# A change to a kernel

A Trainium2 kernel in raw Bass. Each change is traced through the code before it is run; then its result is given, and at the end why.

## The inputs

From the reference program:

~~~python
kernel_name = 'mk_xattn_seq_d4_seqx_r4_0c6d8c'
~~~

The reference program's inputs, by name, type and shape:

~~~text
x: float32 [2, 1024, 256]
ctx_1024: float32 [2, 77, 256]
mask_1xS2_bf0: bool [1, 77]
L0_xattn_norm1_scale: float32 [256]
L0_xattn_norm2_scale: float32 [256]
L0_xattn_Wq: float32 [256, 256]
L0_xattn_bq: float32 [256]
L0_xattn_Wk: float32 [256, 256]
L0_xattn_bk: float32 [256]
L0_xattn_Wv: float32 [256, 256]
L0_xattn_bv: float32 [256]
L0_xattn_Wz: float32 [256, 256]
L0_xattn_bz: float32 [256]
L0_xattn_Wgz: float32 [256, 256]
L0_xattn_bgz: float32 [256]
L0_xattn_Wgh: float32 [256, 256]
L0_xattn_bgh: float32 [256]
L0_xattn_Wg1: float32 [256, 64]
L0_xattn_bg1: float32 [64]
L0_xattn_Wg2: float32 [64, 256]
L0_xattn_bg2: float32 [256]
L0_xattn_Wgc1: float32 [256, 64]
L0_xattn_bgc1: float32 [64]
L0_xattn_Wgc2: float32 [64, 256]
L0_xattn_bgc2: float32 [256]
L0_xattn_Awq: float32 [256, 256]
L0_xattn_abq: float32 [256]
L0_xattn_Awk: float32 [256, 256]
L0_xattn_abk: float32 [256]
L0_xattn_Awv: float32 [256, 256]
L0_xattn_abv: float32 [256]
L0_xattn_Awo: float32 [256, 256]
L0_xattn_abo: float32 [256]
L0_xattn_Wf1: float32 [256, 1024]
L0_xattn_bf1: float32 [1024]
L0_xattn_Wf2: float32 [1024, 256]
L0_xattn_bf2: float32 [256]
L1_xattn_norm1_w: float32 [256]
L1_xattn_norm1_b: float32 [256]
L1_xattn_norm2_w: float32 [256]
L1_xattn_norm2_b: float32 [256]
L1_xattn_norm3_w: float32 [256]
L1_xattn_norm3_b: float32 [256]
L1_xattn_gamma1: float32 [256]
L1_xattn_gamma2: float32 [256]
L1_xattn_fc1_w: float32 [4, 256]
L1_xattn_fc1_b: float32 [4]
L1_xattn_fc2_w: float32 [256, 4]
L1_xattn_fc2_b: float32 [256]
L2_xattn_Wq: float32 [256, 256]
L2_xattn_bq: float32 [256]
L2_xattn_Wk: float32 [256, 256]
L2_xattn_bk: float32 [256]
L2_xattn_Wv: float32 [256, 256]
L2_xattn_bv: float32 [256]
L2_xattn_Wo: float32 [256, 256]
L2_xattn_ln_gamma: float32 [256]
L2_xattn_ln_beta: float32 [256]
L3_xattn_m_norm_w: float32 [256]
L3_xattn_in_proj_w: float32 [256, 1288]
L3_xattn_conv_w: float32 [768, 4]
L3_xattn_conv_b: float32 [768]
L3_xattn_dt_bias: float32 [8]
L3_xattn_A_log: float32 [8]
L3_xattn_D_skip: float32 [8]
L3_xattn_gnorm_w: float32 [512]
L3_xattn_out_proj_w: float32 [512, 256]
L3_xattn_ca_ln_w: float32 [256]
L3_xattn_ca_ln_b: float32 [256]
L3_xattn_Wq: float32 [256, 256]
L3_xattn_Wk: float32 [256, 256]
L3_xattn_Wv: float32 [256, 256]
L3_xattn_Wo: float32 [256, 256]
~~~

## The kernel

This version passes the check below. Parts that the changes do not touch are left out, as marked.

~~~python
from contextlib import ExitStack
import numpy as np
import concourse.bass as bass
from concourse import mybir
F32 = mybir.dt.float32
BF16 = mybir.dt.bfloat16
I32 = mybir.dt.int32
U8 = mybir.dt.uint8
ALU = mybir.AluOpType
ACT = mybir.ActivationFunctionType
AX = mybir.AxisListType
P = 128
B, S, D, M = 2, 1024, 256, 77
DC = D // P
T = 512
J = S // T
SUB = T // P
MP = 96
SLOTS = 8
HALF = 4 * M
FF = 1024
DQ = D // 4
DI, DS, HM, PD = 512, 128, 8, 64
XBC = (DI + 2 * DS) // P
TAPS = 4
HEADS0, HEADS2, HEADS3 = 8, 16, 8
SWEEPS_BF, SWEEPS_F = 3, 3
FALLBACK_TEST = ALU.is_lt
TOL = 2.0 ** -19
# ... lines 30 to 54 left out
CONST = {"ident": (0, 128), "mean": (128, 256), "last": (256, 384), "m32": (384, 388), "m16": (388, 396),
         "future": (396, 524), "ones": (524, 652), "eps6": (652, 653), "eps5": (653, 654), "den": (654, 660)}
NCONST = 660
# ... lines 58 to 60 left out
    def put(name, v):
        c[:, CONST[name][0]:CONST[name][1]] = v
# ... lines 63 to 72 left out
    rows = np.zeros((8, HM * P + T), np.float32)
# ... lines 74 to 76 left out
def xattn_stack_kernel(nc, xT, ctxT, mask, vecs, m0, m1, m2, rows6, consts, rowconsts, outT):
    vcol, nvec, mats, sizes = layout()
    with ExitStack() as ctx:
        def sb(name, shape, dt=F32):
            return ctx.enter_context(nc.sbuf_tensor(name, shape, dt))
        sems = {}
        SHARED = (
# ... lines 84 to 99 left out
        before, home = {}, {}
        for group in SHARED:
            n = 0
            for name, comes in group:
                before[name], home[name] = n, "_".join(g[0] for g in group)
                n += comes
        STARTED = {"vector": ("opg", "x1", "utok", "x3", "x4", "y", "xh"), "scalar": ("yy",), "gpsimd": ("u5x", "u6x", "wx")}
        for names in STARTED.values():
            for name in names:
                before[name] = 1
        def begin(eng, engine):
            for name in STARTED[engine]:
                eng.sem_inc(sem(name), 1)
        def sem(name):
            name = home.get(name, name)
            if name not in sems:
                sems[name] = ctx.enter_context(nc.semaphore(name))
            return sems[name]
        def after(name, n):
            return sem(name), n + before.get(name, 0)
        X = sb("X", [P, DC, B, S])
        CX = sb("CX", [P, DC, B * M])
        CN = sb("CN", [P, NCONST])
        RC = sb("RC", [8, HM * P + T])
        VC = sb("VC", [P, nvec])
        WA = sb("WA", [P, sizes[0]])
        WB = sb("WB", [P, sizes[2]])
        R6 = WA[0:6, sizes[1]:sizes[1] + 5 * D].rearrange("p (a n) -> p a n", a=5)
        KB = sb("KB", [P, B, 2, 2 * HALF])
        VB = sb("VB", [P, B, 2, 6, P])
        VS = sb("VS", [M, B, D])
        CB = sb("CB", [P, 32])
        MX = sb("MX", [P, B, 2, SLOTS])
        RS = sb("RS", [P, B, 2, SLOTS])
        ARENA = 26640
        AR = sb("AR", [P, ARENA])
        ps = ctx.enter_context(nc.psum_tensor("ps", [P, 8, 512], F32))
        def cn(name, rows=P):
            return CN[0:rows, CONST[name][0]:CONST[name][1]]
        def v(name, k=0):
            return VC[:, vcol[name][0] + k:vcol[name][0] + k + 1]
        def w(name, chunks):
            which, lo, hi = mats[name]
            return (WA, WA, WB)[which][:, lo:hi].rearrange("p (c n) -> p c n", c=chunks)
        class Carver:
            def __init__(self, at=0):
                self.at = at
            def take(self, *shape, parts=P):
                n = int(np.prod(shape))
                a = AR[0:parts, self.at:self.at + n]
                self.at += n
                assert self.at <= ARENA, self.at
                if len(shape) == 1:
                    return a
                names = "abcdef"[:len(shape)]
                pat = "p (" + " ".join(names) + ") -> p " + " ".join(names)
                return a.rearrange(pat, **{k: s for k, s in zip(names[:-1], shape[:-1])})
        c1 = Carver()
        XN = c1.take(DC, B, S)
        H = c1.take(DC, B, J, T + 1)
        lower = c1.at
        Z = c1.take(DC, B, S)
        ZG = c1.take(DC, B, S)
        OPG = c1.take(DC, B, S)
        sweeps_at = c1.at
        UG = [[c1.take(T) for _ in range(DC)] for _ in range(B)]
        GZ = [[c1.take(T) for _ in range(DC)] for _ in range(B)]
        AA = [[c1.take(T) for _ in range(DC)] for _ in range(B)]
        HB = VB[:, :, :, :, :].rearrange("p a b c d -> p (a b c d)")[:, 0:DC * B * J * (T + 2) // 2].bitcast(BF16).rearrange(
            "p (c b j s) -> p c b j s", c=DC, b=B, j=J)
        WGB = KB[:, :, :, :].rearrange("p a b c -> p (a b c)")[:, 0:DC * D // 2].bitcast(BF16).rearrange(
            "p (c n) -> p c n", c=DC)
        OKC = sb("OKC", [P, 8])
        TOT = sb("TOT", [1, 4])
        FLAG = sb("FLAG", [1, 4], I32)
        UX = sb("UX", [P, 4, DC, B])
        c1b = Carver(sweeps_at)
        SQ = [c1b.take(DC, T) for _ in range(B)]
        RT = [c1b.take(T) for _ in range(B)]
        GG = [c1b.take(T) for _ in range(B)]
        c1c = Carver(DC * B * S)
        GB = [c1c.take(DC, T) for _ in range(B)]
        assert c1c.at <= lower
        c3 = Carver(lower)
        QS = [c3.take(DC, T) for _ in range(B)]
        PT = [c3.take(6, T) for _ in range(B)]
        ST = [c3.take(DC, T) for _ in range(B)]
        PR = [[c3.take(SLOTS, MP) for _ in range(2)] for _ in range(B)]
        XC = [c3.take(DC, T) for _ in range(B)]
        RTB = [c3.take(T) for _ in range(B)]
        FH = [[QS[b][:, k, :] if k < 2 else PT[b][:, k - 2, :] for k in range(8)] for b in range(B)]
        c4 = Carver(c3.at)
        NX = c4.take(DC, B * M)
        NXS = c4.take(DC, B * M)
        NF = c4.take(B, 4)
        FT6 = c4.take(DC, 6)
        ET6 = c4.take(DC, 6)
        UT = c4.take(B, SUB * J, 8)
        MN = c4.take(B, SUB * J)
        c4r = Carver(0)
        F6C = c4r.take(D)
        E6 = c4r.take(D)
        E1 = c4r.take(D)
        C1 = c4r.take(D)
        G6 = c4r.take(64)
        GS = c4r.take(64)
        U5 = c4r.take(B, S)
        UU = c4r.take(B, S)
        YY = c4r.take(B, S)
        assert c4r.at <= lower
        PE1 = [[PT[b][:, k, :] for k in range(4)] for b in range(B)]
        U5S = [PT[b][:, 4, :] for b in range(B)]
        U6S = [PT[b][:, 5, :] for b in range(B)]
        WU = [ST[b][:, 0, :] for b in range(B)]
        RM = [ST[b][:, 1, :] for b in range(B)]
        c7 = Carver(0)
        XBW = XBC * (T + TAPS - 1)
        xb = [c7.take(XBW) for _ in range(B)]
        XB = [a.rearrange("p (c n) -> p c n", c=XBC) for a in xb]
        CV = [c7.take(XBC, T) for _ in range(B)]
        ZS = [c7.take(SUB, DI) for _ in range(B)]
        LAM = [c7.take(T) for _ in range(B)]
        ROWS = [c7.take(T) for _ in range(B)]
        LNG = [c7.take(T) for _ in range(B)]
        RB = [c7.take(HM, P) for _ in range(B)]
        BT = [c7.take(224) for _ in range(B)]
        STATE = [c7.take(DI) for _ in range(B)]
        HIST = [c7.take(XBC, TAPS - 1) for _ in range(B)]
        XN3 = [c7.take(DC, T) for _ in range(B)]
        SSQ = c7.take(B, SUB)
        SSR = c7.take(B, SUB)
        EEN = c7.take(B, HM)
        SQ7 = [CV[b][:, 0:2, :] for b in range(B)]
        RT7 = [CV[b][:, 2, :] for b in range(B)]
        ET = [ZS[b][:, 0, :] for b in range(B)]
        DTV = [ZS[b][:, 1, :] for b in range(B)]
        DM = [xb[b][:, 0:1024].rearrange("p (h n) -> p h n", h=HM) for b in range(B)]
        XTK = [xb[b][:, 1024:1536] for b in range(B)]
        DTX = [xb[b][:, 1536:2048] for b in range(B)]
        WX = [xb[b][:, 2048:2560] for b in range(B)]
        SE = [xb[b][:, 2560:3072] for b in range(B)]
        TOT6 = sb("TOT6", [6, 2])
        MKU = sb("MKU", [P, -(-M // 4)], I32)
        KEEP = sb("KEEP", [P, M])
        NEG = sb("NEG", [P, M])
        class Chain:
            PER = 160
            def __init__(self, eng, name):
                self.eng, self.sem, self.base, self.n, self.j = eng, sem(name), 0, 0, 0
            def link(self, ins):
                self.n += 1
                ins.then_inc(self.sem, 1)
                self.eng.wait_ge(self.sem, self.j * self.PER + (self.base + self.n))
            def enter(self, j):
                self.base += self.n
                self.n, self.j = 0, j
            def turn(self):
                assert self.n < self.PER, self.n
                self.eng.sem_inc(self.sem, self.PER - self.n)
            def leave(self, trips):
                self.base += self.PER * trips
                self.n, self.j = 0, 0
        def mm(out, lhsT, rhs, first=True, last=True):
            return nc.tensor.matmul(out, lhsT, rhs, start=first, stop=last)
        def nk(j, per, k):
            return j * per + (k + 1)
        def n2(j, b):
            return nk(j, B, b)
        def tj(j):
            return bass.ds(j * T, T)
        def feat(w_, c, mo):
            return w_[:, c, mo * P:(mo + 1) * P]
        def bc(a, n, axis):
            a = a.unsqueeze(axis)
            shape = list(a.shape)
            shape[axis] = n
            return a.broadcast_to(shape)
        def bank(b, k):
            return ps[:, 4 * b + k, :]
        BS = range(B)
        vidx = {"CQb": 0, "gcb": 2, "zgb": 3, "xob": 5, "q3b": 7, "A": 9}
        def cb(name, k=0):
            return CB[:, vidx[name] + k:vidx[name] + k + 1]
        CQ = w("WqT", 2)
        CG = w("WkT", 2)
        NORMS = {"r1": 0, "r2": B * J, "cn": 2 * B * J, "l1": 2 * B * J + 1, "x3": 3 * B * J + 1, "r3": 4 * B * J + 1, "l3": 5 * B * J + 1}
        CENTRED = {"cn": 0, "l1": 1, "x3": B * J + 1, "l3": 2 * B * J + 1}
        LAYER = {"a0": 0, "a2": 1, "a3": 2}
        STEPS = {"a0": 0, "a2": 8 * J, "a3": 24 * J}
        CHUNKS = {"a0": 0, "a2": 4 * J, "a3": 8 * J}
        def norm_pe(pe, p, j, src, sq, mean, width=T, bs=BS):
            if mean:
                for b in bs:
                    pe.wait_ge(*after("norm_sum", CENTRED[p] + nk(j, len(bs), b)))
                    mm(bank(b, 0)[:, 0:width], cn("mean"), sq[b][:, 0, 0:width]).then_inc(sem("norm_mean"), 1)
            for b in bs:
                pe.wait_ge(*after("norm_sqs", NORMS[p] + nk(j, len(bs), b)))
                mm(bank(b, 1)[:, 0:width], cn("mean"), sq[b][:, 0, 0:width]).then_inc(sem("norm_ms"), 1)
        def norm_act(act, p, j, src, sq, rt, eps, mean, xc=None, width=T, bs=BS):
            for b in bs:
                if mean:
                    act.wait_ge(*after("norm_xc", CENTRED[p] + nk(j, len(bs), b)))
                nc.scalar.activation(sq[b][:, :, 0:width], xc[b][:, :, 0:width] if mean else src(b), ACT.Square).then_inc(sem("norm_sq"), 1)
            for b in bs:
                act.wait_ge(*after("norm_ms", NORMS[p] + nk(j, len(bs), b)))
                nc.scalar.activation(rt[b][:, 0:width], bank(b, 1)[:, 0:width], ACT.Sqrt, bias=cn(eps)).then_inc(sem("norm_rt"), 1)
        def norm_dve(dve, ch, p, j, src, sq, rt, out, mean, xc=None, width=T, bs=BS):
            if mean:
                for b in bs:
                    nc.vector.tensor_tensor(sq[b][:, 0, 0:width], src(b)[:, 0], src(b)[:, 1], ALU.add).then_inc(sem("norm_sum"), 1)
                for b in bs:
                    dve.wait_ge(*after("norm_mean", CENTRED[p] + nk(j, len(bs), b)))
                    nc.vector.tensor_tensor(xc[b][:, :, 0:width], src(b), bc(bank(b, 0)[:, 0:width], DC, 1), ALU.subtract).then_inc(sem("norm_xc"), 1)
            for b in bs:
                dve.wait_ge(*after("norm_sq", NORMS[p] + nk(j, len(bs), b)))
                nc.vector.tensor_tensor(sq[b][:, 0, 0:width], sq[b][:, 0, 0:width], sq[b][:, 1, 0:width], ALU.add).then_inc(sem("norm_sqs"), 1)
            for b in bs:
                dve.wait_ge(*after("norm_rt", NORMS[p] + nk(j, len(bs), b)))
                ch.link(nc.vector.reciprocal(rt[b][:, 0:width], rt[b][:, 0:width]))
                nc.vector.tensor_tensor(out(b), xc[b][:, :, 0:width] if mean else src(b), bc(rt[b][:, 0:width], DC, 1), ALU.mult).then_inc(sem("norm_xn"), 1)
        def prep_pe(pe, p, wk, wv):
            for g in range(2):
                for c in range(DC):
                    last = mm(ps[:, g, 0:B * M], feat(wk, c, g), CX[:, c, :], c == 0, c == DC - 1)
                last.then_inc(sem("kv_kp"), 1)
            for b in BS:
                for c in range(DC):
                    last = mm(ps[0:M, 2, b * D:(b + 1) * D], CX[:, c, b * M:(b + 1) * M], wv[:, c, :], c == 0, c == DC - 1)
            last.then_inc(sem("kv_vp"), 1)
        def prep_act(act, p):
            act.wait_ge(*after("kv_vp", LAYER[p] + 1))
            nc.scalar.activation(VS[:, :, :].rearrange("m b n -> m (b n)"), ps[0:M, 2, :], ACT.Copy).then_inc(sem("kv_vs"), 1)
        def prep_dve(dve, ch, p, bias, hg, masked=False):
            for g in range(2):
                dve.wait_ge(*after("kv_kp", 2 * LAYER[p] + g + 1))
                for b in BS:
                    out = KB[:, b, g, 0:hg * M].rearrange("p (h m) -> p h m", h=hg)
                    ins = nc.vector.scalar_tensor_tensor(out=out, in0=bc(ps[:, g, b * M:(b + 1) * M], hg, 1), scalar=v(bias, g) if bias else 0.0,
                                                         in1=bc(cn("m32" if hg == 4 else "m16"), M, 2), op0=ALU.add, op1=ALU.mult)
                    if masked:
                        ch.link(ins)
                        ins = nc.vector.tensor_tensor(out, out, bc(KEEP[:, :], hg, 1), ALU.mult)
                    ins.then_inc(sem("kv_kb"), 1)
        def prep_sp(sp, p, hg):
            sp.wait_ge(*after("kv_vz", LAYER[p] + 1))
            sp.wait_ge(*after("kv_vs", LAYER[p] + 1))
            width, n = P // hg, 0
            for h in range(hg):
                m = 0
                while m < M:
                    chunk, part = divmod(MP * h + m, P)
                    k = min(M - m, P - part)
                    for b in BS:
                        sp.dma_start(VB[part:part + k, b, :, chunk, h * width:(h + 1) * width],
                                     VS[m:m + k, b, :].rearrange("m (g n) -> m g n", g=2)[:, :, h * width:(h + 1) * width]
                                     ).then_inc(sem("kv_vb"), 16)
                        n += 1
                    m += k
            return n
        def pieces(hg):
            return B * sum(1 + ((MP * h) // P != (MP * h + M - 1) // P) for h in range(hg))
        def steps(units):
            return [(u, s, b) for u in range(units) for s in range(SUB) for b in BS]
# ... lines 363 to 389 left out
                        last = nc.tensor.transpose(bank(b, 2 + k // 4)[:, (k % 4) * P:(k % 4 + 1) * P], flat[:, k * P:(k + 1) * P], cn("ident"))
# ... lines 391 to 400 left out
        def ctx_at(units, k, b):
            return 2 * b + k if units == 1 else 2 * k + b
# ... lines 403 to 425 left out
        def attn_dve(dve, ch, p, j, units, masked=False):
# ... lines 427 to 456 left out
        def attn_pool(pool, p, j, units):
            seq = steps(units)
            per = len(seq)
            for n, (u, s, b) in enumerate(seq):
                k = (n // 2) % 2
                pr = PR[b][k][:, :, 0:M]
                pool.wait_ge(*after("att_ri", STEPS[p] + nk(j, per, n)))
                nc.gpsimd.tensor_tensor(pr, pr, bc(RS[:, b, k, :], M, 2), ALU.mult).then_inc(sem("att_pn"), 1)
        def lin_pe(pe, sig, j, wname_or_ap, rhs, order, ready=None):
            for b in BS:
                if ready is not None:
                    ready(b)
                for mo in range(DC):
                    for c in range(DC):
                        last = mm(bank(b, order[mo]), feat(wname_or_ap, c, mo), rhs(b, c), c == 0, c == DC - 1)
                    last.then_inc(sem(sig), 1)
        block = ctx.enter_context(nc.Block())
        def xs(b, j):
            return X[:, :, b, tj(j)]
        def cx_src(b):
            return CX[:, :, :]
        @block.sync
        def _(sp):
            sp.dma_start(VC[:, :], vecs).then_inc(sem("ld_vec"), 16)
            sp.dma_start(CN[:, :], consts).then_inc(sem("ld_cn"), 16)
            sp.dma_start(CX[:, :, :].rearrange("p c n -> p (c n)"), ctxT).then_inc(sem("ld_cx"), 16)
            a, z_ = mats["WqT"][1], mats["Awo"][2]
            sp.dma_start(WA[:, a:z_], m0[:, a:z_]).then_inc(sem("ld_w0"), 16)
            sp.dma_start(WA[:, 0:a], m0[:, 0:a]).then_inc(sem("ld_kv0"), 16)
            sp.dma_start(WA[:, z_:sizes[0]], m0[:, z_:sizes[0]]).then_inc(sem("ld_ffn"), 16)
            sp.dma_start(RC[:, :], rowconsts).then_inc(sem("ld_rc"), 16)
            sp.dma_start(WB[:, :], m2).then_inc(sem("ld_w12"), 16)
            sp.dma_start(MKU[:, :], mask.broadcast_to([P, -(-M // 4)])).then_inc(sem("ld_mask"), 16)
            prep_sp(sp, "a0", 4)
            sp.wait_ge(*after("x1", B * J))
            sp.dma_start(WA[0:6, sizes[1]:sizes[1] + 5 * D], rows6).then_inc(sem("ld_r6"), 16)
            sp.dma_start(WA[:, 0:sizes[1]], m1).then_inc(sem("ld_w3"), 16)
            prep_sp(sp, "a2", 8)
            prep_sp(sp, "a3", 4)
            with sp.Fori(0, J) as j:
                for b in BS:
                    sp.wait_ge(*after("y", n2(j, b)))
                    sp.dma_start(outT[:, :, b, tj(j)], X[:, :, b, tj(j)]).then_inc(sem("st"), 16)
            sp.wait_ge(*after("st", 16 * B * J))
        @block.gpsimd
        def _(pool):
            begin(pool, "gpsimd")
            nc.gpsimd.dma_start(X[:, :, :, :].rearrange("p c b s -> p (c b s)"), xT).then_inc(sem("ld_x"), 16)
            def products(j):
                for q in range(2 * B):
                    jj, b = q // B, q % B
                    for mo in range(DC):
                        pool.wait_ge(*after("g", nk(j, 8, 2 * q + mo)))
                        nc.gpsimd.tensor_tensor(GZ[b][mo], UG[b][mo], Z[:, mo, b, jj * T:(jj + 1) * T], ALU.mult).then_inc(sem("gz"), 1)
# ... lines 511 to 513 left out
            pool.wait_ge(*after("decided", 1))
            nc.gpsimd.memset(VB[:, :, :, :, :].rearrange("p a b c d -> p (a b c d)"), 0.0).then_inc(sem("kv_vz"), 1)
            for b in BS:
                for k in range(2):
                    nc.gpsimd.memset(PR[b][k].rearrange("p h m -> p (h m)"), 0.0).then_inc(sem("pr0"), 1)
            with pool.Fori(0, J) as j:
                attn_pool(pool, "a0", j, 1)
            pool.wait_ge(*after("x1", B * J))
            nc.gpsimd.memset(VB[:, :, :, :, :].rearrange("p a b c d -> p (a b c d)"), 0.0).then_inc(sem("kv_vz"), 1)
            for t in (UU, YY):
                nc.gpsimd.memset(t[0:33].rearrange("p b s -> p (b s)"), 0.0).then_inc(sem("uy0"), 1)
            for t in (G6, GS):
                nc.gpsimd.memset(t[0:6], 0.0).then_inc(sem("g60"), 1)
            pool.wait_ge(*after("uy0", 2))
            pool.wait_ge(*after("g60", 2))
            nc.gpsimd.memset(YY[32:33].rearrange("p b s -> p (b s)"), 1.0).then_inc(sem("y1s"), 1)
            for b in BS:
                nc.gpsimd.memset(U5S[b][0:6], 1.0).then_inc(sem("us1"), 1)
                nc.gpsimd.memset(U6S[b][0:6], 1.0).then_inc(sem("us1"), 1)
            pool.wait_ge(*after("y1s", 1))
            pool.wait_ge(*after("us1", 4))
            with pool.Fori(0, J) as j:
                for b in BS:
                    pool.wait_ge(*after("f", nk(j, 4, 2 * b + 1)))
                    pool.wait_ge(*after("ld_x", 16))
                    nc.gpsimd.tensor_copy(X[:, :, b, tj(j)], QS[b]).then_inc(sem("fx"), 1)
                for b in BS:
                    pool.wait_ge(*after("b1_ri", n2(j, b)))
                    pr = PR[b][0][:, 0:4, 0:M]
                    nc.gpsimd.tensor_tensor(pr, pr, bc(RS[:, b, 0, 0:4], M, 2), ALU.mult).then_inc(sem("b1_pn"), 1)
                for b in BS:
                    pool.wait_ge(*after("h4", n2(j, b)))
                    pool.wait_ge(*after("ld_x", 16))
                    nc.gpsimd.tensor_copy(U5[0:6, b, tj(j)], U5S[b][0:6]).then_inc(sem("u5x"), 1)
                for b in BS:
                    pool.wait_ge(*after("u6", n2(j, b)))
                    pool.wait_ge(*after("ld_x", 16))
                    nc.gpsimd.tensor_copy(UU[0:6, b, tj(j)], U6S[b][0:6]).then_inc(sem("u6x"), 1)
            pool.wait_ge(*after("x2", 4 * B))
            with pool.Fori(0, J) as j:
                attn_pool(pool, "a2", j, 2)
            pool.wait_ge(*after("x3", 4 * J))
            for b in BS:
                nc.gpsimd.memset(HIST[b].rearrange("p c n -> p (c n)"), 0.0).then_inc(sem("m0"), 1)
                nc.gpsimd.memset(STATE[b], 0.0).then_inc(sem("m0"), 1)
                nc.gpsimd.memset(ROWS[b][0:96], 0.0).then_inc(sem("m0"), 1)
                nc.gpsimd.memset(LNG[b][0:40], 0.0).then_inc(sem("m0"), 1)
                nc.gpsimd.memset(RB[b][0:40].rearrange("p h n -> p (h n)"), 0.0).then_inc(sem("m0"), 1)
            nc.gpsimd.memset(VB[:, :, :, :, :].rearrange("p a b c d -> p (a b c d)"), 0.0).then_inc(sem("kv_vz"), 1)
            pool.wait_ge(*after("m0", 10))
# ... lines 564 to 583 left out
                        nc.gpsimd.tensor_tensor(WX[b].rearrange("p (h n) -> p h n", h=HM), x3, bc(BT[b][:, P + 64:P + 72], PD, 2), ALU.mult).then_inc(sem("wx"), 1)
# ... lines 585 to 591 left out
        def _(pe):
# ... lines 593 to 636 left out
            def sweep(j, hin, wgt):
                for q in range(2 * B):
                    jj, b = q // B, q % B
                    pe.wait_ge(*after("h", nk(j, 8, 2 * q + 1)))
                    for mo in range(DC):
                        for c in range(DC):
                            last = mm(bank(b, 2 * jj + mo), wgt[:, c, mo * P:(mo + 1) * P], hin[:, c, b, jj, 0:T], c == 0, c == DC - 1)
                        last.then_inc(sem("hm"), 1)
# ... lines 645 to 704 left out
                last = nc.tensor.transpose(ps[:, 2, 8 * c:8 * c + 6], F6C[0:6, c * P:(c + 1) * P], cn("ident", 6)[:, 0:6])
# ... lines 706 to 708 left out
                last = nc.tensor.transpose(ps[:, 3, 8 * c:8 * c + 6], E6[0:6, c * P:(c + 1) * P], cn("ident", 6)[:, 0:6])
# ... lines 710 to 723 left out
            pe.wait_ge(*after("nf", 1))
            with pe.Fori(0, J) as j:
                pe.wait_ge(*after("utok", j * 8))
                pe.wait_ge(*after("yy", j * B))
                norm_pe(pe, "l1", j, None, ST, True)
                for b in BS:
                    pe.wait_ge(*after("f", nk(j, 4, 2 * b + 1)))
# ... lines 731 to 737 left out
                        last = nc.tensor.transpose(bank(b, 3)[0:M, s * P:(s + 1) * P], PR[b][0][:, s, 0:M], cn("ident"))
# ... lines 739 to 746 left out
                for b in BS:
                    pe.wait_ge(*after("wu", n2(j, b)))
                    pe.wait_ge(*after("ld_cn", 16))
                    mm(bank(b, 2)[0:64, :], cn("ones", 6)[:, 0:64], WU[b][0:6, :]).then_inc(sem("var_mm"), 1)
                for b in BS:
                    pe.wait_ge(*after("u6", n2(j, b)))
                    pe.wait_ge(*after("ld_cn", 16))
                    mm(bank(b, 3)[0:64, :], GS[0:6, :], U6S[b][0:6, :]).then_inc(sem("y_mm"), 1)
                    for s in range(SUB):
                        last = nc.tensor.transpose(bank(b, 0)[:, 8 * s:8 * s + 6], U6S[b][0:6, s * P:(s + 1) * P], cn("ident", 6)[:, 0:6])
                    last.then_inc(sem("ut_mm"), 1)
            pe.wait_ge(*after("u6x", B * J))
            pe.wait_ge(*after("yy", B * J))
            pe.wait_ge(*after("utok", 8 * J))
            for t in range(SUB * J):
                for b in BS:
                    if t >= 2:
                        pe.wait_ge(*after("mn", 2 * (t - 2) + b + 1))
                    for half in range(2):
                        last = mm(bank(b, 2 * (t % 2) + half), UU[0:6, b, t * P:(t + 1) * P], YY[0:6, b, half * T:(half + 1) * T])
                    last.then_inc(sem("p1"), 1)
            for b in BS:
                pe.wait_ge(*after("mn", 2 * (SUB * J - 1) + b + 1))
                for t in range(SUB * J):
                    last = nc.tensor.transpose(bank(b, t // 4)[0:1, (t % 4) * P:(t % 4 + 1) * P], MN[:, b, t:t + 1], cn("ident"))
                last.then_inc(sem("mr_mm"), 1)
            for half in range(2):
                for k in range(SUB * J + 1):
                    for b in BS:
                        n = (half * 8 + k) * 2 + b
                        if k < 8:
                            if k == 0 and half == 0:
                                pe.wait_ge(*after("mrow", b + 1))
                                pe.wait_ge(*after("y1s", 1))
                            if n >= 4:
                                pe.wait_ge(*after("p2e", n - 4 + 1))
                            mm(bank(b, k % 2), YY[0:33, b, k * P:(k + 1) * P], UU[0:33, b, half * T:(half + 1) * T]).then_inc(sem("p2"), 1)
                        if k >= 1:
                            pe.wait_ge(*after("p2e", n - 2 + 1))
                            if k == 1 and half == 1:
# ... lines 787 to 790 left out
                for b in BS:
                    pe.wait_ge(*after("o6", 2 * half + b + 1))
                    mm(bank(b, 3)[0:6, :], cn("den", 6), RM[b][0:6, :]).then_inc(sem("den_mm"), 1)
                for b in BS:
                    pe.wait_ge(*after("oo", 2 * half + b + 1))
# ... lines 796 to 828 left out
            with pe.Fori(0, J) as j:
# ... lines 830 to 858 left out
                for s in range(SUB):
                    for b in BS:
                        k = 2 * s + b
                        sub = slice(s * P, (s + 1) * P)
                        if s == 0:
                            pe.wait_ge(*after("xs", n2(j, b)))
                            pe.wait_ge(*after("rows", n2(j, b)))
                            pe.wait_ge(*after("zs", nk(j, 8, 6 + b)))
                        else:
                            pe.wait_ge(*after("y7", nk(j, 8, k - 2)))
                            pe.wait_ge(*after("s7", nk(j, 8, k - 2)))
                        for c in range(4):
                            last = nc.tensor.transpose(bank(b, 0)[:, c * P:(c + 1) * P], CV[b][:, c, sub], cn("ident"))
                        last.then_inc(sem("xtk_mm"), 1)
                        nc.tensor.transpose(bank(b, 1)[:, 0:P], CV[b][:, 4, sub], cn("ident"))
                        nc.tensor.transpose(bank(b, 1)[:, P:P + 96], ROWS[b][0:96, sub], cn("ident", 96)[:, 0:96])
# ... lines 875 to 880 left out
                        mm(bank(b, 1)[:, 384:392], cn("last"), BT[b][:, P + 32:P + 40]).then_inc(sem("een_mm"), 1)
# ... lines 882 to 905 left out
                            last = nc.tensor.transpose(bank(b, s % 2)[:, c * P:(c + 1) * P], ZS[b][:, s, :][:, c * P:(c + 1) * P], cn("ident"))
# ... lines 907 to 926 left out
                        last.then_inc(sem("y_mm3"), 1)
        @block.scalar
        def _(act):
            begin(act, "scalar")
            act.wait_ge(*after("ld_cn", 16))
            act.wait_ge(*after("ld_vec", 16))
            act.wait_ge(*after("ld_x", 16))
            with act.Fori(0, J) as j:
                act.wait_ge(*after("opg", j * B))
                norm_act(act, "r1", j, lambda b: xs(b, j), SQ, RT, "eps6", False)
                for b in BS:
                    for mo in range(DC):
                        act.wait_ge(*after("z_mm", nk(j, 4, 2 * b + mo)))
                        nc.scalar.activation(Z[:, mo, b, tj(j)], bank(b, 2 + mo), ACT.Identity, bias=v("bz", mo)).then_inc(sem("z"), 1)
                act.wait_ge(*after("wready", 1))
                for b in BS:
# ... lines 943 to 949 left out
            def gates(j):
                for q in range(2 * B):
                    for mo in range(DC):
                        act.wait_ge(*after("u", nk(j, 8, 2 * q + mo)))
                        nc.scalar.activation(UG[q % B][mo], UG[q % B][mo], ACT.Sigmoid).then_inc(sem("g"), 1)
# ... lines 955 to 1000 left out
            with act.Fori(0, J) as j:
# ... lines 1002 to 1011 left out
                for b in BS:
                    act.wait_ge(*after("h4_mm", n2(j, b)))
                    if j is not None:
                        act.wait_ge(*after("u5x", j * B))
                    nc.scalar.activation(U5S[b][0:4, :], bank(b, 0)[0:4, :], ACT.Gelu, bias=v("fc1b")[0:4]).then_inc(sem("h4"), 1)
                for b in BS:
                    act.wait_ge(*after("var_mm", n2(j, b)))
                    nc.scalar.activation(RM[b][0:6, :], bank(b, 2)[0:6, :], ACT.Sqrt, bias=cn("eps5", 6)).then_inc(sem("rm"), 1)
                act.wait_ge(*after("uy0", 2))
                for b in BS:
                    act.wait_ge(*after("y_mm", n2(j, b)))
                    nc.scalar.activation(YY[0:6, b, tj(j)], bank(b, 3)[0:6, :], ACT.Copy).then_inc(sem("yy"), 1)
            for b in BS:
                act.wait_ge(*after("mr_mm", b + 1))
                act.wait_ge(*after("uy0", 2))
                nc.scalar.activation(UU[32:33, b, :], ps[0:1, 4 * b:4 * b + 2, :].rearrange("p k n -> p (k n)"), ACT.Copy).then_inc(sem("mrow"), 1)
            for half in range(2):
                for k in range(SUB * J):
                    for b in BS:
                        n = (half * 8 + k) * 2 + b
                        act.wait_ge(*after("p2", n + 1))
                        nc.scalar.activation(PE1[b][k % 4], bank(b, k % 2), ACT.Exp).then_inc(sem("p2e"), 1)
            prep_act(act, "a2")
            with act.Fori(0, J) as j:
                act.wait_ge(*after("x3", j * 4))
                for b in BS:
                    for mo in range(DC):
# ... lines 1039 to 1044 left out
            with act.Fori(0, J) as j:
# ... lines 1046 to 1064 left out
                for b in BS:
                    act.wait_ge(*after("lam", n2(j, b)))
                    act.wait_ge(*after("m0", 10))
                    nc.scalar.activation(ROWS[b][32:40], LAM[b][0:8], ACT.Exp).then_inc(sem("el"), 1)
                    act.wait_ge(*after("led", n2(j, b)))
                    nc.scalar.activation(ROWS[b][64:72], ROWS[b][64:72], ACT.Exp).then_inc(sem("ew"), 1)
                for s in range(SUB):
                    for b in BS:
                        k = 2 * s + b
                        act.wait_ge(*after("z3_mm", nk(j, 8, k)))
                        act.wait_ge(*after("rows", n2(j, b)))
                        nc.scalar.activation(ZS[b][:, s, :], bank(b, (3, 0)[s % 2]), ACT.Silu).then_inc(sem("zs"), 1)
                for b in BS:
                    act.wait_ge(*after("cv", nk(j, 12, XBC * b + 5)))
# ... lines 1079 to 1111 left out
        def _(dve):
# ... lines 1113 to 1118 left out
            TT, TS, STT = nc.vector.tensor_tensor, nc.vector.tensor_scalar, nc.vector.scalar_tensor_tensor
# ... lines 1120 to 1144 left out
                    TS(OPG[:, :, b, tj(j)], GB[b], 1.0, None, ALU.add).then_inc(sem("opg"), 1)
# ... lines 1146 to 1204 left out
                        nc.vector.tensor_copy(H[:, :, :, jj, 0:1], H[:, :, :, jj - 1, T:T + 1]).then_inc(sem("xh"), 1)
# ... lines 1206 to 1215 left out
                        TT(H[:, :, :, jj, bass.ds(t + 1, 1)].rearrange("p c b s -> p c (b s)"), UX[:, 3], UX[:, 1], ALU.add).then_inc(sem("xh"), 1)
# ... lines 1217 to 1243 left out
                    ins.then_inc(sem("x1"), 1)
# ... lines 1245 to 1264 left out
            dve.sem_inc(sem("e1"), 1)
            with dve.Fori(0, J) as j:
                ch.enter(j)
                norm_dve(dve, ch, "l1", j, lambda b: xs(b, j), ST, RTB, lambda b: XC[b], True, XC)
                for b in BS:
                    dve.wait_ge(*after("norm_xn", NORMS["l1"] + n2(j, b)))
                    for c in range(DC):
# ... lines 1272 to 1281 left out
                for b in BS:
                    dve.wait_ge(*after("h4", n2(j, b)))
                    dve.wait_ge(*after("wu_mm", n2(j, b)))
                    TT(WU[b][0:6, :], bank(b, 1)[0:6, :], U5S[b][0:6, :], ALU.mult).then_inc(sem("wu"), 1)
                for b in BS:
                    dve.wait_ge(*after("rm", n2(j, b)))
                    dve.wait_ge(*after("us1", 4))
                    dve.wait_ge(*after("u6x", j * B))
                    ch.link(nc.vector.reciprocal(RM[b][0:6, :], RM[b][0:6, :]))
                    TT(U6S[b][0:5, :], U5S[b][0:5, :], RM[b][0:5, :], ALU.mult).then_inc(sem("u6"), 1)
                for b in BS:
                    dve.wait_ge(*after("ut_mm", n2(j, b)))
                    for s in range(SUB):
                        nc.vector.tensor_copy(UT[:, b, bass.ds(j * SUB + s, 1), 0:6].rearrange("p a n -> p (a n)"), bank(b, 0)[:, 8 * s:8 * s + 6]).then_inc(sem("utok"), 1)
                ch.turn()
            ch.leave(J)
            for t in range(SUB * J):
                for b in BS:
                    k = 2 * (t % 2)
                    dve.wait_ge(*after("p1", 2 * t + b + 1))
                    nc.vector.tensor_reduce(MN[:, b, t:t + 1], ps[:, 4 * b + k:4 * b + k + 2, :].rearrange("p k n -> p (k n)"), AX.X, ALU.max, negate=True).then_inc(sem("mn"), 1)
            dve.wait_ge(*after("fx", B * J))
            for half in range(2):
                for b in BS:
                    dve.wait_ge(*after("o6_mm", 2 * half + b + 1))
                    nc.vector.tensor_copy(RM[b][0:6, :], bank(b, 2)[0:6, :]).then_inc(sem("o6"), 1)
                for b in BS:
                    dve.wait_ge(*after("den_mm", 2 * half + b + 1))
                    ch.link(nc.vector.reciprocal(WU[b][0:6, :], bank(b, 3)[0:6, :]))
                    TT(WU[b][0:6, :], WU[b][0:6, :], RM[b][0:6, :], ALU.mult).then_inc(sem("oo"), 1)
                for b in BS:
                    for mo in range(DC):
# ... lines 1314 to 1351 left out
            ET_A = cb("A")[0:8]
# ... lines 1353 to 1357 left out
            with dve.Fori(0, J) as j:
# ... lines 1359 to 1379 left out
                for b in BS:
# ... lines 1381 to 1385 left out
                    lam = LAM[b][0:8].rearrange("p (s n) -> p s n", s=SUB)
                    TT(ROWS[b][64:72].rearrange("p (s n) -> p s n", s=SUB), lam[:, :, P - 1:P].broadcast_to([8, SUB, P]), lam, ALU.subtract).then_inc(sem("led"), 1)
                for b in BS:
                    dve.wait_ge(*after("ew", n2(j, b)))
                    ch.link(nc.vector.tensor_copy(ET[b][64:72], ROWS[b][0:8]))
                    TT(ROWS[b][64:72], ROWS[b][64:72], ET[b][64:72], ALU.mult).then_inc(sem("rows"), 1)
                for s in range(SUB):
                    for b in BS:
                        k = 2 * s + b
                        dve.wait_ge(*after("dmm", nk(j, 8, k)))
                        dve.wait_ge(*after("hist", n2(j, b)))
                        dve.wait_ge(*after("cv", nk(j, 12, 11)))
                        TT(DM[b], ps[:, 4 * b + 2:4 * b + 4, :].rearrange("p k (h n) -> p (k h) n", h=4), bc(cn("future"), HM, 1), ALU.add).then_inc(sem("dms"), 1)
                        dve.wait_ge(*after("xtk", nk(j, 8, k)))
                        dve.wait_ge(*after("bt", nk(j, 8, k)))
# ... lines 1401 to 1428 left out
                    ins.then_inc(sem("x4"), 1)
# ... lines 1430 to 1445 left out
def pack_cols(a, n):
    out = np.zeros((n * P,), np.float32)
    a = np.asarray(a).reshape(-1)
    out[:a.size] = a
    return out.reshape(n, P).T
def kernel(**inputs):
# ... lines 1452 to 1457 left out
    def chunks(a):
        k, n = a.shape
        return a.reshape(k // P, P, n).transpose(1, 0, 2).reshape(P, -1)
    vecs = np.zeros((P, nvec), f)
    def put(name, a, n):
        vecs[:, vcol[name][0]:vcol[name][1]] = pack_cols(a, n)
# ... lines 1464 to 1481 left out
    def putm(name, a):
        which, lo, hi = mats[name]
        packs[which][:, lo:hi] = a
# ... lines 1485 to 1508 left out
    args = [nc.dram_tensor(f"in_{k}", a.shape, mybir.dt.from_np(a.dtype), kind="ExternalInput").ap() for k, a in arrays.items()]
    out = nc.dram_tensor("out", (P, DC, B, S), F32, kind="ExternalOutput").ap()
# ... lines 1511 to 1515 left out
~~~

## The check

Each version is built for the chip and then run in the instruction-level simulator with its race detector on. The run must end, and the outputs must be finite and agree with the reference within bounds. A version can fail by a data race, a semaphore race, a deadlock, NaN or inf, wrong values, a read of memory that it has not written, or a refusal by the build. The simulator fills memory that was never written with NaN and refuses most reads of bytes that still belong to an earlier tile.

## Change 1, to the kernel above

~~~diff
--- before.py
+++ after.py
@@ -103,7 +103,7 @@
             for name, comes in group:
                 before[name], home[name] = n, "_".join(g[0] for g in group)
                 n += comes
-        STARTED = {"vector": ("opg", "x1", "utok", "x3", "x4", "y", "xh"), "scalar": ("yy",), "gpsimd": ("u5x", "u6x", "wx")}
+        STARTED = {"vector": ("opg", "x1", "utok", "x3", "x4", "y", "xh", "u_low", "y_low"), "gpsimd": ("u5x", "wx")}
         for names in STARTED.values():
             for name in names:
                 before[name] = 1
@@ -195,7 +195,9 @@
         FT6 = c4.take(DC, 6)
         ET6 = c4.take(DC, 6)
         UT = c4.take(B, SUB * J, 8)
-        MN = c4.take(B, SUB * J)
+        MN = c4.take(B, SUB * J, 4)
+        MB = c4.take(B * SUB * J * 2).bitcast(BF16).rearrange("p (b t k) -> p b t k", b=B, t=SUB * J)
+        MR = c4.take(B, SUB * J)
         c4r = Carver(0)
         F6C = c4r.take(D)
         E6 = c4r.take(D)
@@ -204,14 +206,21 @@
         G6 = c4r.take(64)
         GS = c4r.take(64)
         U5 = c4r.take(B, S)
-        UU = c4r.take(B, S)
-        YY = c4r.take(B, S)
+        UP = c4r.take(3 * B * S // 2).bitcast(BF16).rearrange("p (k b s) -> p k b s", k=3, b=B)
+        ROWS1 = 9 * 6
+        flat = VB[:, :, :, :, :].rearrange("p a b c d -> p (a b c d)")
+        YP = flat[:, 0:3 * B * S // 2].bitcast(BF16).rearrange("p (k b s) -> p k b s", k=3, b=B)
+        flat = KB[:, :, :, :].rearrange("p a b c -> p (a b c)")
+        US = flat[:, 0:B * S // 2].bitcast(BF16).rearrange("p (b s) -> p b s", b=B)
+        YS = flat[:, B * S // 2:B * S].bitcast(BF16).rearrange("p (b s) -> p b s", b=B)
+        MP3 = c4r.take(B * S // 2).bitcast(BF16).rearrange("p (b s) -> p b s", b=B)
         assert c4r.at <= lower
         PE1 = [[PT[b][:, k, :] for k in range(4)] for b in range(B)]
         U5S = [PT[b][:, 4, :] for b in range(B)]
         U6S = [PT[b][:, 5, :] for b in range(B)]
         WU = [ST[b][:, 0, :] for b in range(B)]
         RM = [ST[b][:, 1, :] for b in range(B)]
+        UR, YR = WU, RM
         c7 = Carver(0)
         XBW = XBC * (T + TAPS - 1)
         xb = [c7.take(XBW) for _ in range(B)]
@@ -491,6 +500,14 @@
             sp.wait_ge(*after("x1", B * J))
             sp.dma_start(WA[0:6, sizes[1]:sizes[1] + 5 * D], rows6).then_inc(sem("ld_r6"), 16)
             sp.dma_start(WA[:, 0:sizes[1]], m1).then_inc(sem("ld_w3"), 16)
+            sp.wait_ge(*after("y1s", 1))
+            sp.wait_ge(*after("u_low", B * J))
+            sp.wait_ge(*after("y_low", B * J))
+            for k in range(9):
+                sp.dma_start(US[6 * k:6 * k + 6], UP[0:6, k // 3]).then_inc(sem("pairs"), 16)
+                sp.dma_start(YS[6 * k:6 * k + 6], YP[0:6, k % 3]).then_inc(sem("pairs"), 16)
+            sp.wait_ge(*after("mrow", B))
+            sp.dma_start(US[ROWS1:ROWS1 + 3], MP3[0:3]).then_inc(sem("pairs"), 16)
             prep_sp(sp, "a2", 8)
             prep_sp(sp, "a3", 4)
             with sp.Fori(0, J) as j:
@@ -519,14 +536,10 @@
             with pool.Fori(0, J) as j:
                 attn_pool(pool, "a0", j, 1)
             pool.wait_ge(*after("x1", B * J))
-            nc.gpsimd.memset(VB[:, :, :, :, :].rearrange("p a b c d -> p (a b c d)"), 0.0).then_inc(sem("kv_vz"), 1)
-            for t in (UU, YY):
-                nc.gpsimd.memset(t[0:33].rearrange("p b s -> p (b s)"), 0.0).then_inc(sem("uy0"), 1)
+            nc.gpsimd.memset(YS[0:ROWS1 + 3].rearrange("p b s -> p (b s)"), 1.0).then_inc(sem("y1s"), 1)
             for t in (G6, GS):
                 nc.gpsimd.memset(t[0:6], 0.0).then_inc(sem("g60"), 1)
-            pool.wait_ge(*after("uy0", 2))
             pool.wait_ge(*after("g60", 2))
-            nc.gpsimd.memset(YY[32:33].rearrange("p b s -> p (b s)"), 1.0).then_inc(sem("y1s"), 1)
             for b in BS:
                 nc.gpsimd.memset(U5S[b][0:6], 1.0).then_inc(sem("us1"), 1)
                 nc.gpsimd.memset(U6S[b][0:6], 1.0).then_inc(sem("us1"), 1)
@@ -545,10 +558,8 @@
                     pool.wait_ge(*after("h4", n2(j, b)))
                     pool.wait_ge(*after("ld_x", 16))
                     nc.gpsimd.tensor_copy(U5[0:6, b, tj(j)], U5S[b][0:6]).then_inc(sem("u5x"), 1)
-                for b in BS:
-                    pool.wait_ge(*after("u6", n2(j, b)))
-                    pool.wait_ge(*after("ld_x", 16))
-                    nc.gpsimd.tensor_copy(UU[0:6, b, tj(j)], U6S[b][0:6]).then_inc(sem("u6x"), 1)
+            pool.wait_ge(*after("pairs", 16 * 19))
+            nc.gpsimd.memset(VB[:, :, :, :, :].rearrange("p a b c d -> p (a b c d)"), 0.0).then_inc(sem("kv_vz"), 1)
             pool.wait_ge(*after("x2", 4 * B))
             with pool.Fori(0, J) as j:
                 attn_pool(pool, "a2", j, 2)
@@ -724,7 +735,7 @@
             pe.wait_ge(*after("nf", 1))
             with pe.Fori(0, J) as j:
                 pe.wait_ge(*after("utok", j * 8))
-                pe.wait_ge(*after("yy", j * B))
+                pe.wait_ge(*after("y_low", j * B))
                 norm_pe(pe, "l1", j, None, ST, True)
                 for b in BS:
                     pe.wait_ge(*after("f", nk(j, 4, 2 * b + 1)))
@@ -755,20 +766,19 @@
                     for s in range(SUB):
                         last = nc.tensor.transpose(bank(b, 0)[:, 8 * s:8 * s + 6], U6S[b][0:6, s * P:(s + 1) * P], cn("ident", 6)[:, 0:6])
                     last.then_inc(sem("ut_mm"), 1)
-            pe.wait_ge(*after("u6x", B * J))
-            pe.wait_ge(*after("yy", B * J))
+            pe.wait_ge(*after("pairs", 16 * 18))
             pe.wait_ge(*after("utok", 8 * J))
             for t in range(SUB * J):
                 for b in BS:
                     if t >= 2:
                         pe.wait_ge(*after("mn", 2 * (t - 2) + b + 1))
                     for half in range(2):
-                        last = mm(bank(b, 2 * (t % 2) + half), UU[0:6, b, t * P:(t + 1) * P], YY[0:6, b, half * T:(half + 1) * T])
+                        last = mm(bank(b, 2 * (t % 2) + half), US[0:ROWS1, b, t * P:(t + 1) * P], YS[0:ROWS1, b, half * T:(half + 1) * T])
                     last.then_inc(sem("p1"), 1)
             for b in BS:
-                pe.wait_ge(*after("mn", 2 * (SUB * J - 1) + b + 1))
+                pe.wait_ge(*after("m_parts", b + 1))
                 for t in range(SUB * J):
-                    last = nc.tensor.transpose(bank(b, t // 4)[0:1, (t % 4) * P:(t % 4 + 1) * P], MN[:, b, t:t + 1], cn("ident"))
+                    last = nc.tensor.transpose(bank(b, t // 4)[0:3, (t % 4) * P:(t % 4 + 1) * P], MN[:, b, t, 1:4], cn("ident"))
                 last.then_inc(sem("mr_mm"), 1)
             for half in range(2):
                 for k in range(SUB * J + 1):
@@ -776,11 +786,10 @@
                         n = (half * 8 + k) * 2 + b
                         if k < 8:
                             if k == 0 and half == 0:
-                                pe.wait_ge(*after("mrow", b + 1))
-                                pe.wait_ge(*after("y1s", 1))
+                                pe.wait_ge(*after("pairs", 16 * 19))
                             if n >= 4:
                                 pe.wait_ge(*after("p2e", n - 4 + 1))
-                            mm(bank(b, k % 2), YY[0:33, b, k * P:(k + 1) * P], UU[0:33, b, half * T:(half + 1) * T]).then_inc(sem("p2"), 1)
+                            mm(bank(b, k % 2), YS[0:ROWS1 + 3, b, k * P:(k + 1) * P], US[0:ROWS1 + 3, b, half * T:(half + 1) * T]).then_inc(sem("p2"), 1)
                         if k >= 1:
                             pe.wait_ge(*after("p2e", n - 2 + 1))
                             if k == 1 and half == 1:
@@ -862,7 +871,7 @@
                         sub = slice(s * P, (s + 1) * P)
                         if s == 0:
                             pe.wait_ge(*after("xs", n2(j, b)))
-                            pe.wait_ge(*after("rows", n2(j, b)))
+                            pe.wait_ge(*after("rows7", n2(j, b)))
                             pe.wait_ge(*after("zs", nk(j, 8, 6 + b)))
                         else:
                             pe.wait_ge(*after("y7", nk(j, 8, k - 2)))
@@ -927,7 +936,6 @@
                         last.then_inc(sem("y_mm3"), 1)
         @block.scalar
         def _(act):
-            begin(act, "scalar")
             act.wait_ge(*after("ld_cn", 16))
             act.wait_ge(*after("ld_vec", 16))
             act.wait_ge(*after("ld_x", 16))
@@ -1017,14 +1025,19 @@
                 for b in BS:
                     act.wait_ge(*after("var_mm", n2(j, b)))
                     nc.scalar.activation(RM[b][0:6, :], bank(b, 2)[0:6, :], ACT.Sqrt, bias=cn("eps5", 6)).then_inc(sem("rm"), 1)
-                act.wait_ge(*after("uy0", 2))
-                for b in BS:
+                for b in BS:
+                    act.wait_ge(*after("u6", n2(j, b)))
+                    nc.scalar.activation(UP[0:6, 0, b, tj(j)], U6S[b][0:6], ACT.Copy).then_inc(sem("u_parts"), 1)
                     act.wait_ge(*after("y_mm", n2(j, b)))
-                    nc.scalar.activation(YY[0:6, b, tj(j)], bank(b, 3)[0:6, :], ACT.Copy).then_inc(sem("yy"), 1)
+                    nc.scalar.activation(YP[0:6, 0, b, tj(j)], bank(b, 3)[0:6, :], ACT.Copy).then_inc(sem("y_parts"), 1)
+                for b in BS:
+                    act.wait_ge(*after("ur", n2(j, b)))
+                    nc.scalar.activation(UP[0:6, 1, b, tj(j)], UR[b][0:6, :], ACT.Copy).then_inc(sem("u_parts"), 1)
+                    act.wait_ge(*after("yr", n2(j, b)))
+                    nc.scalar.activation(YP[0:6, 1, b, tj(j)], YR[b][0:6, :], ACT.Copy).then_inc(sem("y_parts"), 1)
             for b in BS:
                 act.wait_ge(*after("mr_mm", b + 1))
-                act.wait_ge(*after("uy0", 2))
-                nc.scalar.activation(UU[32:33, b, :], ps[0:1, 4 * b:4 * b + 2, :].rearrange("p k n -> p (k n)"), ACT.Copy).then_inc(sem("mrow"), 1)
+                nc.scalar.activation(MP3[0:3, b, :], ps[0:3, 4 * b:4 * b + 2, :].rearrange("p k n -> p (k n)"), ACT.Copy).then_inc(sem("mrow"), 1)
             for half in range(2):
                 for k in range(SUB * J):
                     for b in BS:
@@ -1072,7 +1085,7 @@
                     for b in BS:
                         k = 2 * s + b
                         act.wait_ge(*after("z3_mm", nk(j, 8, k)))
-                        act.wait_ge(*after("rows", n2(j, b)))
+                        act.wait_ge(*after("rows7", n2(j, b)))
                         nc.scalar.activation(ZS[b][:, s, :], bank(b, (3, 0)[s % 2]), ACT.Silu).then_inc(sem("zs"), 1)
                 for b in BS:
                     act.wait_ge(*after("cv", nk(j, 12, XBC * b + 5)))
@@ -1286,9 +1299,19 @@
                 for b in BS:
                     dve.wait_ge(*after("rm", n2(j, b)))
                     dve.wait_ge(*after("us1", 4))
-                    dve.wait_ge(*after("u6x", j * B))
+                    dve.wait_ge(*after("u_low", j * B))
                     ch.link(nc.vector.reciprocal(RM[b][0:6, :], RM[b][0:6, :]))
                     TT(U6S[b][0:5, :], U5S[b][0:5, :], RM[b][0:5, :], ALU.mult).then_inc(sem("u6"), 1)
+                for b in BS:
+                    dve.wait_ge(*after("u_parts", nk(j, 2 * B, b)))
+                    TT(UR[b][0:6, :], U6S[b][0:6], UP[0:6, 0, b, tj(j)], ALU.subtract).then_inc(sem("ur"), 1)
+                    dve.wait_ge(*after("y_parts", nk(j, 2 * B, b)))
+                    TT(YR[b][0:6, :], bank(b, 3)[0:6, :], YP[0:6, 0, b, tj(j)], ALU.subtract).then_inc(sem("yr"), 1)
+                for b in BS:
+                    dve.wait_ge(*after("u_parts", nk(j, 2 * B, B + b)))
+                    TT(UP[0:6, 2, b, tj(j)], UR[b][0:6, :], UP[0:6, 1, b, tj(j)], ALU.subtract).then_inc(sem("u_low"), 1)
+                    dve.wait_ge(*after("y_parts", nk(j, 2 * B, B + b)))
+                    TT(YP[0:6, 2, b, tj(j)], YR[b][0:6, :], YP[0:6, 1, b, tj(j)], ALU.subtract).then_inc(sem("y_low"), 1)
                 for b in BS:
                     dve.wait_ge(*after("ut_mm", n2(j, b)))
                     for s in range(SUB):
@@ -1299,7 +1322,15 @@
                 for b in BS:
                     k = 2 * (t % 2)
                     dve.wait_ge(*after("p1", 2 * t + b + 1))
-                    nc.vector.tensor_reduce(MN[:, b, t:t + 1], ps[:, 4 * b + k:4 * b + k + 2, :].rearrange("p k n -> p (k n)"), AX.X, ALU.max, negate=True).then_inc(sem("mn"), 1)
+                    nc.vector.tensor_reduce(MN[:, b, t, 0:1], ps[:, 4 * b + k:4 * b + k + 2, :].rearrange("p k n -> p (k n)"), AX.X, ALU.max, negate=True).then_inc(sem("mn"), 1)
+            for b in BS:
+                dve.wait_ge(*after("mn", 2 * (SUB * J - 1) + b + 1))
+                ch.link(nc.vector.tensor_copy(MB[:, b, :, 0], MN[:, b, :, 0]))
+                ch.link(nc.vector.tensor_copy(MN[:, b, :, 1], MB[:, b, :, 0]))
+                ch.link(TT(MR[:, b, :], MN[:, b, :, 0], MN[:, b, :, 1], ALU.subtract))
+                ch.link(nc.vector.tensor_copy(MB[:, b, :, 1], MR[:, b, :]))
+                ch.link(nc.vector.tensor_copy(MN[:, b, :, 2], MB[:, b, :, 1]))
+                TT(MN[:, b, :, 3], MR[:, b, :], MN[:, b, :, 2], ALU.subtract).then_inc(sem("m_parts"), 1)
             dve.wait_ge(*after("fx", B * J))
             for half in range(2):
                 for b in BS:
@@ -1388,7 +1419,7 @@
                 for b in BS:
                     dve.wait_ge(*after("ew", n2(j, b)))
                     ch.link(nc.vector.tensor_copy(ET[b][64:72], ROWS[b][0:8]))
-                    TT(ROWS[b][64:72], ROWS[b][64:72], ET[b][64:72], ALU.mult).then_inc(sem("rows"), 1)
+                    TT(ROWS[b][64:72], ROWS[b][64:72], ET[b][64:72], ALU.mult).then_inc(sem("rows7"), 1)
                 for s in range(SUB):
                     for b in BS:
                         k = 2 * s + b
~~~

### Trace

1. The diff in order.
 - STARTED: `u_low`, `y_low` join vector; `yy` and `u6x` go, and with them the scalar entry.
 - Arena: `MN` gains a dim of 4; `MB` and `MR` are new; `UP` and `MP3` replace `UU`, `YY`; `YP` lies on `VB`, `US` and `YS` on `KB`; `UR, YR = WU, RM`.
 - sync: 18 DMAs into `US`/`YS`, then one from `MP3`, all on `pairs`.
 - gpsimd: `uy0` memsets go, `YS` is set to 1.0, the `u6x` copy goes, the `VB` memset moves behind `pairs`.
 - tensor: waits change; p1 uses K=54, p2 K=57; three-row transposes of `MN`.
 - scalar: split copies, `MP3`; `begin` goes.
 - vector: residuals, `m_parts` chain.
 - `rows` becomes `rows7`.

2. Space. `c4r` held 4*256 + 2*64 + 2048 = 3200 before `UU`. `UP` takes 3072 and `MP3` 1024, ending at 7296; `lower` is 4096 + 2*2*2*513 = 8200. `c3` ends at 8200 + 16384 = 24584. `c4` takes 308+308+8+12+12+128 = 776, then 64+32+16, ending at 25472 of 26640. `VB` has 2*2*6*128 = 3072 words, exactly the size of `YP`. `KB` has 2*2*616 = 2464 words against 2048. `MB` has 32 words = 64 bf16 = 2*8*4. All views fit.

3. Does the start count fit? `begin(dve, ...)` increments each vector name once, so `after("u_low", j * B)` asks 1 at j=0, which is met, and 3 at j=1. Loop end gives 1+4 = 5, and sync asks `B * J` + 1 = 5. The same holds for `y_low`. Scalar has no STARTED key and its `begin` is gone, so no KeyError.

4. Splitting loop, j=0. Vector signals `u6` 1 and 2. Scalar waits u6 1, writes UP part 0 for b=0 (`u_parts` 1), waits y_mm 1, writes YP part 0 (`y_parts` 1), then b=1 (2, 2). Vector waits `nk(0,4,0)` = 1, writes `UR`, waits y_parts 1, writes `YR`; b=1 uses 2. Scalar then waits ur 1 and yr 1 and raises both to 3, and b=1 to 4. Vector waits `nk(0,4,2)` = 3 and 4. At j=1 the values are 5, 6, 7, 8. Is there a cycle? PE gives y_mm for b=0 after u6 1 and needs nothing from the new signals until the next j. None.

5. Do `UR`/`YR` overwrite live data? `WU` was read by PE var_mm, which precedes `rm`, which vector awaited. `RM` was read by the u6 product; u6 leads to y_mm, then y_parts, before `YR` is written. In the next trip vector's `norm_sum` writes `ST[b][:, 0]` after vector itself waited for scalar's part 1 reads. Scalar's Square writes `ST[b][:, 1]` only after norm_xc of j+1, later on vector than the y_low reads. The Trainium skill states VectorE's queue is strict FIFO, but also that program order alone does not make a same-engine read-after-write safe. Each such read here, of `U6S`, `UR` and `YR`, passes through a scalar signal that itself waited for the producer. Ordered.

6. `U6S` reuse at j=1: vector waits u_low 3. Scalar's read precedes u_parts, PE's y_mm and transposes precede the awaited ut_mm. Row 5 comes from gpsimd through `us1`, awaited by vector before u6. The removed `u6x` wait has no remaining reader.

7. PSUM bank 3. Scalar reads `bank(b, 3)`, then vector reads it only after y_parts, so the two reads never meet. While b=0 is handled by vector, scalar may read bank 7, a different bank; PE transposes go to banks 0 and 4. PE's next write waits `y_low` at the loop top, 3 at j=1, after both yr. Closed by that wait.

8. `KB` and `VB` reuse. The `YS` memset follows x1 on gpsimd; sync waits x1, y1s, u_low, y_low before the DMAs. The memset covers rows 0:57, the DMAs overwrite 0:54, leaving ones in 54:57. `US[0:54]` is filled by nine DMAs and rows 54:57 by the last. Source parts 0 and 1, from scalar, are covered because vector waited for them before the low parts. Source and destination are both bf16, shape [6,2,1024].

9. Can `pairs` at 288 be met by another mix? The nineteenth DMA waits `mrow`, which needs mr_mm, which needs m_parts, which needs all p1, and p1 follows `pairs` 288. So 288 means exactly the eighteen. 304 means all.

10. Moved `VB` memset: it waits 304, so the YP sources have been read. `prep_sp("a2")` waits kv_vz, and sync has already issued the nineteenth DMA. Gpsimd owes nothing between there and x2. The a2 prep on tensor and vector is in left-out lines; prep_act for a2 stands after all Exp work. No printed line puts a `KB` writer inside layer 1.

11. Arithmetic. Block k pairs U part k//3 with Y part k%3, giving all nine products. Three bf16 parts cover a 24-bit mantissa. p1 gives rows by u; p2 swaps operands and adds the three m parts times one. Both operands are bf16 from partition 0, output 512 fp32 in one bank. Legal.

12. `m_parts`, b=0: wait mn 15, then copy to MB, copy back to MN slot 1, subtract to MR, copy to MB, copy to MN slot 2, each linked; the last subtract signals. The links come after `ch.leave(J)` with j=0, so thresholds are plain counts. Transposes of `MN[:, b, t, 1:4]` put [3,128] in banks 4b and 4b+1, whose last reduces are awaited. Scalar reads both; p2 starts after 304, hence after mrow. Every byte is written before its read.

13. Names. All printed users of `rows` are renamed: PE, scalar and vector. `uy0`, `yy`, `u6x` have no printed user left. SHARED is left out; whether `uy0` or `rows` sits in a group with a later member cannot be told. Semaphores grow by nine new names less four old, net five; the total cannot be formed against the 256 the Trainium skill gives.

14. Weighing: the riskiest new access is the DMA fill of `US`/`YS` over `KB` with its later matmul reads, closed by `sp.wait_ge(*after("x1", B * J))`, the y1s/u_low/y_low waits and `pairs`. No fault follows from the printed lines; the residue is the unseen SHARED table and semaphore total. The forecast is a pass.

Verdict before the run: it passes the check (chance of passing: 73 in 100).

### Result

The version failed with a data race.

~~~text
RaceCondition: Single-core race (core 0)
WRITE(AR) without proper synchronization with prior op READ(AR) which is DVE instruction #461, but this WRITE is only synchronized with DVE instructions through #460.
Prior Instruction I-5005 : DVE TensorTensor out=[dt.bfloat16@AR_set:R[DVE_tmp_5016][[53280, 6], [1, 512]]] in=[dt.float32@AR_set+16392:[[26640, 6], [1, 512]], dt.bfloat16@AR_set:R[DVE_tmp_5010][[53280, 6], [1, 512]]] op=AluOpType.subtract  update:S[u_low]++1
Current Instruction I-4838 : DVE TensorTensor out=[dt.float32@AR_set+16392:[[26640, 128], [1, 512]]] in=[dt.float32@X_set:R[DVE_tmp_4843][[4096, 128], [1, 512]], dt.float32@X_set:R[DVE_tmp_4849][[4096, 128], [1, 512]]] op=AluOpType.add  update:S[norm_sum]++1
~~~

## Trying a fix

The message sets the u_low subtract (I-5005, DVE #461), which reads AR at 16392, against the norm_sum add (I-4838), which writes there. Offset 8200 + 2048 + 6144 = 16392 is ST[0][:, 0], hence WU[0] and, by `UR, YR = WU, RM`, UR[0]. The old loop had no vector read of WU, only PE's. Now vector itself reads UR last, signals u_low, and the next trip's norm_dve overwrites ST[b][:, 0] without any wait on u_low. Its waits on y_parts reach back through scalar only to the last yr subtract, #460. Queue order does not order this pair. Vector must therefore await both u_low signals before norm_sum; b=1 has the same slip. ST[b][:, 1] is already guarded: PE awaits y_low before norm_mean, which leads to norm_xc and Square.

~~~diff
--- before.py
+++ after.py
@@ -1279,4 +1279,5 @@
             with dve.Fori(0, J) as j:
                 ch.enter(j)
+                dve.wait_ge(*after("u_low", j * B))
                 norm_dve(dve, ch, "l1", j, lambda b: xs(b, j), ST, RTB, lambda b: XC[b], True, XC)
                 for b in BS:
~~~

The added wait asks 1 at j=0, met by the start increment, and 3 at j=1, met by both u_low subtracts of trip 0, so every UR read precedes the overwrite. Those subtracts stand earlier in vector's own queue, so no cycle arises. After the loop RM and WU are rewritten only behind pairs, which awaits both low signals. The remaining risk is a hidden fault in left-out lines or in the shared semaphore table; a pass is likelier. Chance of passing: 82 in 100.

The patched version failed with a data race.

~~~text
RaceCondition: Single-core race (core 0)
READ(AR) without proper synchronization with prior op WRITE(AR) which is Pool instruction #116, but this READ is only synchronized with Pool instructions through #115.
Prior Instruction I-319 :  PL TensorCopy out=[dt.float32@AR_set:R[Pool_tmp_324][[26640, 6], [1, 512]]] in=[dt.float32@AR_set+12296:[[26640, 6], [1, 512]]]  update:S[u5x]++1
Current Instruction I-1596 :  PE Matmult out=[dt.float32@ps_set+1536:[[4096, 128], [1, 512]]] in=[dt.float32@AR_set+1664:[[26640, 6], [1, 512]], dt.float32@AR_set+768:[[26640, 6], [1, 128]]] start_tensor_calc=False stop_tensor_calc=True tile_size=(32, 128) tile_position=(0, 0)  update:S[zg_mm_f1_mm_h4_mm_p1_x2_mm_xtk_mm]++1
~~~

### A second try, on top of the first

The run shows that the first fault is gone; another that it hid now shows. Pool #116 is the u5x copy from AR 12296, which is U5S[0] (10248 + 4 * 512). PE reads 768, C1, and 1664 = 1152 + 512, the j=1 half of U5[0], likely for x2_mm, yet knows Pool only through #115. The old PE wait on u6x covered this: those copies followed every u5x copy on Pool. Change 1 deleted copies and wait, and pairs carries no Pool progress past y1s, so step 6's claim about the removed wait was incomplete. PE must await all u5x copies. Where u6x stood, the wait covers every later read of U5, both b and both j. It also orders later reuse of PT[b][:, 4] that follows PE.

~~~diff
--- before.py
+++ after.py
@@ -767,4 +767,5 @@
                         last = nc.tensor.transpose(bank(b, 0)[:, 8 * s:8 * s + 6], U6S[b][0:6, s * P:(s + 1) * P], cn("ident", 6)[:, 0:6])
                     last.then_inc(sem("ut_mm"), 1)
+            pe.wait_ge(*after("u5x", B * J))
             pe.wait_ge(*after("pairs", 16 * 18))
             pe.wait_ge(*after("utok", 8 * J))
~~~

The wait asks 4 + 1 = 5: one start increment from begin and one from each of four Pool copies. Inside the loop those copies wait for ld_x, met long before, and for h4, f and b1_ri signals, these three raised from work inside the loop that PE has issued by then, so no cycle arises. It restores the order that u6x gave, and no space changes. The risk left is another hidden reliance on a deleted signal in left-out lines, chiefly in layers 2 and 3. A pass is likelier than not. Chance of passing: 80 in 100.

The patched version passed the check.

The check confirms both waits together; neither was tested alone in a pass, and the patched version was not run on a chip. They cure both gaps and leave the split intact. "pairs carries no Pool progress past y1s" is false: `u_low` leads back to `us1` and, through h4 at j=1, to the first trip's u5x copies. Naming x2_mm guessed at left-out lines. The later `u_low` wait is now redundant; `norm_sum` now waits until both `u_low` subtractions of the trip before have completed.

## Why change 1 failed

The message gives the rule that decides the first case: a write must be synchronised with the earlier read of the same bytes, even when both are on the vector queue. Before the change tensor's `var_mm` was the last reader of `WU`, and vector's wait on `rm` covered it.

The second message gives the other rule: a read on tensor must be ordered after the gpsimd write of its bytes. The wait on `u6x` did that for `U5`. In the failing version nothing that tensor awaited before this read covered the last trip's copies. No queue orders two engines, so the next paragraph speaks of the first case alone.

On a chip this is likely harmless (not run). The Trainium skill calls VectorE's queue strict FIFO, and its measured same-engine hazard is a read after a write, removed by one intervening DVE op. Here a write follows a read with eleven instructions between: three low subtractions and eight `utok` copies.

The trace in hindsight. Step 5 failed. It asked about this very reuse and closed it with "after vector itself waited for scalar's part 1 reads". That covers scalar's read of `UR`, while vector reads `UR` once more, in the `u_low` subtraction that follows that wait. Where it named same-engine order, the step spoke only of reads after writes. Listing the last reader of `WU` before and after the change would have shown that it had moved to vector itself.

Step 6 failed too, with "The removed `u6x` wait has no remaining reader". It looked at vector's reuse of `U6S` and not at what tensor's wait on `u6x` also carried. Step 9 asked which DMAs `pairs` counts, but not which gpsimd writes that count leaves out. The second run showed the resulting race, and the patched version passes with tensor's wait on `u5x` in its place. Step 14 failed in turn with "No fault follows from the printed lines": the race on `UR` follows from them.

To carry over. When a scratch view gets a new last reader on the engine that rewrites it in the next loop trip, find the wait on that engine that covers this exact read. A wait that covers the instruction before it does not satisfy this checker. When a wait is deleted, list the earlier work on the signalling engine that it also covered.
